# A change to a kernel

A Trainium2 kernel in raw Bass. Each change is traced through the code before it is run; then its result is given, and at the end why.

## The inputs

From the reference program:

~~~python
kernel_name = 'mk_conv_seq_d2_conv_nchw256_r2_7018dc'
~~~

The reference program's inputs, by name, type and shape:

~~~text
x: float32 [4, 128, 32, 32]
L0_conv_W_in1: float32 [512, 128]
L0_conv_conv_w1: float32 [256, 4]
L0_conv_conv_b1: float32 [256]
L0_conv_W_x1: float32 [40, 256]
L0_conv_W_dt1: float32 [256, 8]
L0_conv_b_dt1: float32 [256]
L0_conv_A_log1: float32 [256, 16]
L0_conv_D_skip1: float32 [256]
L0_conv_W_out1: float32 [128, 256]
L0_conv_W_in2: float32 [512, 128]
L0_conv_conv_w2: float32 [256, 4]
L0_conv_conv_b2: float32 [256]
L0_conv_W_x2: float32 [40, 256]
L0_conv_W_dt2: float32 [256, 8]
L0_conv_b_dt2: float32 [256]
L0_conv_A_log2: float32 [256, 16]
L0_conv_D_skip2: float32 [256]
L0_conv_W_out2: float32 [128, 256]
L1_conv_gamma0: float32 [128]
L1_conv_beta0: float32 [128]
L1_conv_w0: float32 [128, 128, 3, 3]
L1_conv_gamma1: float32 [128]
L1_conv_beta1: float32 [128]
L1_conv_w1: float32 [128, 128, 3, 3]
~~~

## The kernel

This version passes the check below. Parts that the changes do not touch are left out, as marked.

~~~python
from contextlib import ExitStack
import concourse.bass as bass
from concourse import mybir
ALU = mybir.AluOpType
ACT = mybir.ActivationFunctionType
AX = mybir.AxisListType
F32 = mybir.dt.float32
BF16 = mybir.dt.bfloat16
F32R = mybir.dt.float32r
NB, C, H, W = 4, 128, 32, 32
HW = H * W
D = C
L = W
E_IN = 2 * D
HALVES = E_IN // 128
NST = 16
RANK = D // 16
VECTORS = 3
KCONV = 4
TOKENS = NB * HW
CHUNK = 512
CSEQ = CHUNK // L
BLOCKS = CHUNK // 128
MAMBAS = 2
CHUNKS_PER_IMAGE = HW // CHUNK
ITEMS_PER_IMAGE = CHUNKS_PER_IMAGE * MAMBAS
ITEMS = NB * ITEMS_PER_IMAGE
LAST = ITEMS * NST
BC = 2 * NST
PARTS = 2
LPAD = KCONV - 1
TAPS = 9
EPS = 1e-5
TILES = NB * 2
# ... lines 35 to 39 left out
PAIRS = 2
# ... lines 41 to 43 left out
TURNED = (1, 3, 6, 7, 10, 13, 14, 15)
PLAIN = tuple(s for s in range(NST) if s not in TURNED)
POOL_C = (0, 1, 2, 3, 7, 8, 10, 12, 14, 15)
DVE_C = tuple(s for s in range(NST) if s not in POOL_C)
B_GROUPS = ((0,), (2,), (4, 5), (8, 9), (11, 12))
# ... lines 49 to 62 left out
PE_DBC = 6
PE_DT = 7
PE_B_TOK = 9
PE_U_TOK = (11, 12)
# ... lines 67 to 70 left out
ACT_B_TOK = 12
ACT_U_TOK = (13, 14)
POOL_U = 8
LATE_SUMS = sum(e < 0 for states in PE_SUMS.values() for e in states)
# ... lines 75 to 81 stand in the diff
LAST_DECAYS = {1: (2, 3), 2: (4, 5), 3: (6,), 4: (7,), 6: (8, 9), 7: (10,), 9: (11, 12), 10: (13,), 12: (14,), 13: (15,)}
LAST_PRODUCTS = {0: (5,), 1: (6,), 3: (7,), 4: (9,), 5: (10,), 7: (12,), 8: (13,), 10: (14,), 12: (15,)}
# ... lines 84 to 90 left out
def ahead(n):
    return LAST - NST + LAST_TURNED[2] if n == LAST - NST + TURNED[2] else n
def is_turned(n):
    return n % NST in (TURNED if n < LAST - NST else LAST_TURNED)
def before_turned(n):
    m = min(n, LAST - NST)
    return before(TURNED, m) + sum(s < n - m for s in LAST_TURNED)
# ... lines 98 to 106 left out
def mamba_conv_kernel(nc, t, out):
    x = t["x"]
    ctx = ExitStack()
    with ctx:
# ... lines 111 to 115 left out
        ident2 = sb("ident2", [128, 64])
        d_diag = [sb(f"d_diag{m}", [128, HALVES, 64]) for m in range(2)]
# ... lines 118 to 125 left out
        XROWS = BC + RANK
# ... lines 127 to 142 left out
        conv_b, b_dt, d_skip = ([vectors[m][:, HALVES * v:HALVES * v + HALVES] for m in range(2)]
# ... lines 144 to 156 left out
        k_raw = [tok[:, n * C * TAPS:(n + 1) * C * TAPS] for n in range(2)]
        k_sign = [tok[:, (4 + n) * C * TAPS // 2:(5 + n) * C * TAPS // 2].bitcast(BF16) for n in range(2)]
# ... lines 159 to 168 left out
        u_tok = sb("u_tok", [128, BLOCKS, E_IN])
        b_tok = [sb(f"b_tok{m}", [128, BLOCKS, NST]) for m in range(2)]
        product = [sb(f"product{j}", [128, BLOCKS, E_IN]) for j in range(PRODUCTS)]
        dbc = sb("dbc", [XROWS, CHUNK])
        wide = sb("wide", [128, len(PLAIN) + NST, CHUNK])
        b_wide, c_wide = wide[:, 0:len(PLAIN), :], wide[:, len(PLAIN):, :]
# ... lines 175 to 182 left out
        nothing = nothing_f.bitcast(F32R)
# ... lines 184 to 191 left out
        banks = ctx.enter_context(nc.psum_tensor("bank", [128, 8, CHUNK], F32))
        bank = [banks[:, i, :] for i in range(8)]
        pair = [banks[:, HALVES * j:HALVES * j + HALVES, :] for j in range(PAIRS)]
        y_sum = banks[:, 4:6, :]
        work = [bank[6], bank[7]]
# ... lines 197 to 205 left out
        load_k = sem("load_k")
# ... lines 207 to 209 left out
        twin_ready = sem("twin_ready")
# ... lines 211 to 213 left out
        k_signed = sem("k_signed")
        k_mm = sem("k_mm")
        k_copied = sem("k_copied")
        k_summed = sem("k_summed")
        k_mean_ready = sem("k_mean_ready")
        setup_mm = sem("setup_mm")
        setup_act = sem("setup_act")
        setup_dve = sem("setup_dve")
# ... lines 222 to 224 left out
        b_tok_mm = sem("b_tok_mm")
# ... lines 226 to 230 left out
        b_tok_ready = sem("b_tok_ready")
        dt_ready = sem("dt_ready")
        u_ready = sem("u_ready")
        dt_far = sem("dt_far")
        u_tok_ready = sem("u_tok_ready")
        product_ready = sem("product_ready")
# ... lines 237 to 239 left out
        b_loaded = [sem(f"b_loaded{q}") for q in range(len(B_GROUPS))]
        c_loaded = [sem(f"c_loaded{q}") for q in range(len(C_GROUPS))]
        plain_decay = sem("plain_decay")
        plain_input = sem("plain_input")
# ... lines 244 to 247 left out
        diag_ready = sem("diag_ready")
# ... lines 249 to 265 left out
        def wait(eng, semaphore, count):
            if count > 0:
                eng.wait_ge(semaphore, count)
# ... lines 269 to 293 left out
        def tile(n):
            return state[:, n % SLOTS, :, :]
        def flat(halves):
            return halves.rearrange("p h n -> p (h n)")
        def over_halves(row):
            return row.unsqueeze(1).to_broadcast([128, HALVES, CHUNK])
# ... lines 300 to 312 left out
        def load_w_x(eng, m):
            w = t[f"L0_conv_W_x{m + 1}"]
            eng.dma_start(w_x_raw[m][0:BC, :], w[RANK:RANK + BC, :]).then_inc(load_small[m], 16)
            eng.dma_start(w_x_raw[m][BC:XROWS, :], w[0:RANK, :]).then_inc(load_small[m], 16)
# ... lines 317 to 320 left out
        def load_w_dt(eng, m):
            eng.wait_ge(zeros, m + 1)
# ... lines 323 to 327 left out
        def load_w_out(eng, m):
            rows = t[f"L0_conv_W_out{m + 1}"].rearrange("c (h i q) -> c i h q", h=HALVES, i=2)
            for i in range(2):
                eng.dma_start(w_out_raw[m][:, 128 * i:128 * i + 128].rearrange("c (h q) -> c h q", h=HALVES),
                              rows[:, i, :, :]).then_inc(load_out[m], 16)
# ... lines 333 to 335 left out
        K_LOADS = 16 * 2
        def tap_groups(m):
            return [("tap", m, [w_tap_raw[m][:, h, k, :] for k in range(KCONV)], 128, (0, 128),
                     w_tap[m][:, h, :, :].rearrange("p k e -> p (k e)")) for h in range(HALVES)]
        def z_group(m):
            return ("z", m, [w_in_raw[m][:, HALVES + h, :] for h in range(HALVES)], 128, (0, 128),
                    w_z[m][:, :, :].rearrange("p i (h q) -> p h i q", h=HALVES))
        def small_groups(m):
            return [("small", m, [vectors_raw[m]], VECTORS * HALVES, (0, 128), vectors[m][:, :]),
                    ("small", m, [w_x_raw[m][:, 128 * h:128 * h + 128] for h in range(HALVES)], XROWS, (0, 128),
                     w_x[m][:, :, :].rearrange("p a e -> p (a e)")),
                    ("small", m, [w_dt_raw[m][:, h, :] for h in range(HALVES)], 128, (BC, XROWS), w_dt[m][BC:, :])]
        def out_group(m):
            return ("out", m, [w_out_raw[m][:, 128 * h:128 * h + 128] for h in range(HALVES)], 128, (0, 128),
                    w_out[m][:, :, :].rearrange("p a e -> p (a e)"))
# ... lines 351 to 376 stand in the diff
            if what == "x":
                src = src.rearrange("p (q l) -> p q l", l=L)
            if what == "z":
                src = src.rearrange("p (h i q) -> p h i q", h=HALVES, i=2)
            eng.wait_ge(setup_mm, g + 1)
            copy(target, src).then_inc(done, 1)
        @block.sync
        def _(sp):
            load_w_in(sp, 0)
            load_w_x(sp, 0)
# ... lines 387 to 401 stand in the diff
                    sp.dma_start(beta[n][:, :], t[f"L1_conv_beta{n}"].rearrange("(p a) -> p a", a=1)).then_inc(load_norm, 16)
            def store_rows(k):
                if k >= 2:
                    for q in range(len(B_GROUPS)):
                        sp.wait_ge(b_loaded[q], 16 * (k - 1))
                    for q in range(len(C_GROUPS)):
                        sp.wait_ge(c_loaded[q], 16 * (k - 1))
                sp.wait_ge(dbc_ready, k + 1)
                sp.dma_start(bc_rows[k % 2], dbc[0:BC, :]).then_inc(rows_stored, 16)
                sp.wait_ge(rows_stored, 16 * (k + 1))
            def spread(wide, first, k, row, count, loaded):
                sp.dma_start(wide[:, first:first + count, :].rearrange("p s n -> p (s n)"),
                             bc_rows[k % 2][row:row + count, :].rearrange("s n -> (s n)").unsqueeze(0)
                             .to_broadcast([128, count * CHUNK])).then_inc(loaded, 16)
            def spread_b(k, q):
                states = B_GROUPS[q]
                if k > 0:
                    sp.wait_ge(plain_input, before_plain(NST * (k - 1) + states[-1] + 1))
                spread(b_wide, PLAIN.index(states[0]), k, states[0], len(states), b_loaded[q])
            def spread_c(k, q):
                if k > 0:
                    for s in C_GROUPS[q]:
                        wait_output(sp, NST * (k - 1) + s)
                spread(c_wide, C_GROUPS[q][0], k, NST + C_GROUPS[q][0], len(C_GROUPS[q]), c_loaded[q])
            for k in range(ITEMS):
# ... lines 427 to 442 left out
                if k % ITEMS_PER_IMAGE == ITEMS_PER_IMAGE - 1:
                    b = k // ITEMS_PER_IMAGE
                    sp.wait_ge(z_mm, 2 * (k + 1))
                    sp.dma_start(res[b], x[b].rearrange("c h w -> c (h w)")).then_inc(load_res[b], 16)
            for n in range(TILES):
                sp.wait_ge(y_ready, n + 1)
                b, half = n // 2, n % 2
                sp.dma_start(out[b].rearrange("c h w -> c (h w)")[:, half * CHUNK:(half + 1) * CHUNK],
                             res_half(n)).then_inc(y_stored, 16)
            sp.wait_ge(y_stored, 16 * TILES)
        @block.gpsimd
        def _(pool):
# ... lines 455 to 461 left out
            pool.memset(ident2[:, :], 0.0).then_inc(consts, 1)
            for i in range(2):
                pool.wait_ge(consts, 4)
                if i > 0:
                    pool.wait_ge(twin_ready, i)
                pool.affine_select(out=ident2[:, :], in_=ident2[:, :], compare_op=ALU.not_equal, fill=1.0,
                                   base=-64 * i, pattern=[[-1, 64]], channel_multiplier=1).then_inc(twin_ready, 1)
            def times_b(n):
# ... lines 470 to 476 stand in the diff
                pool.tensor_tensor(tile(n), u[:, :, :], over_halves(b_wide[:, PLAIN.index(s), :]),
                                   ALU.mult).then_inc(plain_input, 1)
            def times_c(n):
# ... lines 480 to 483 left out
                pool.tensor_tensor(tile(n), tile(n), over_halves(c_wide[:, n % NST, :]),
                                   ALU.mult).then_inc(output_pool, 1)
            def prepare(k, s):
# ... lines 487 to 489 left out
                if s == POOL_U:
                    wait(pool, dt_ready, HALVES * (k + 1))
                    wait(pool, xc_ready, 2 * k + 2)
                    wait(pool, u_tok_mm, 2 * k)
                    wait(pool, plain_input, before_plain(NST * k))
                    if k > 0:
                        pool.tensor_tensor(u[:, :, :], dt[m][:, :, :], xc[m][:, :, :], ALU.mult).then_inc(u_ready, 1)
                    wait(pool, u_ready, k + 1)
                    pool.memset(dt[m][:, :, :].rearrange("p h (q l) -> p (h q) l", l=L)[:, :, 0:1],
                                FAR).then_inc(dt_far, 1)
            def pads():
                wait(pool, plain_input, before_plain(LAST))
                for s in range(COVERED):
                    wait_output(pool, LAST - NST + s)
                for part in range(PARTS):
                    pool.memset(parts[part][:, 0:PART:PADDED], 0.0).then_inc(pads_ready, 1)
# ... lines 506 to 508 left out
            for k in range(-1, ITEMS):
                for s in range(NST):
                    n = NST * k + s
                    times_c(n - 1)
                    for b in POOL_B.get(s, ()):
# ... lines 514 to 518 left out
        def _(act):
            def copy(o, i_):
                return act.activation(o, i_, ACT.Copy)
            load_conv_w(act, 0)
            load_x_tokens(act, 0)
# ... lines 524 to 530 stand in the diff
                act.wait_ge(a_exp, m + 1)
                act.wait_ge(zeros, 5)
# ... lines 533 to 549 stand in the diff
                    act.wait_ge(k_mean_ready, 1)
                    act.activation(k_mean_sq[:, :], k_mean[:, :], ACT.Square).then_inc(k_mean_ready, 1)
            def plain_decays(n):
                if n >= LAST or is_turned(n):
                    return
                k, s = n // NST, n % NST
                wait(act, dt_far, k + 1)
                wait_pair_free(act, n)
                for h in range(HALVES):
                    act.activation(pair[n % PAIRS][:, h, :], dt[k % 2][:, h, :], ACT.Exp,
                                   scale=a_neg[k % 2][:, h, s:s + 1]).then_inc(plain_decay, 1)
            def turned_decays(n):
                if n >= LAST:
                    return
                k, s = n // NST, n % NST
                wait(act, dt_far, k + 1)
                wait_slot_free(act, n)
                for h in range(HALVES):
                    act.activation(tile(n)[:, h, :], dt[k % 2][:, h, :], ACT.Exp,
                                   scale=a_neg[k % 2][:, h, s:s + 1]).then_inc(turned_decay, 1)
# ... lines 570 to 574 left out
            def products(n):
                if n >= LAST:
                    return
                k, s = n // NST, n % NST
                j = before_turned(n)
                wait(act, u_tok_ready, 2 * k + 2)
                wait(act, b_tok_ready, k + 1)
                wait(act, turned_input, j - PRODUCTS + 1)
                for blk in range(BLOCKS):
                    act.activation(product[j % PRODUCTS][:, blk, :], u_tok[:, blk, :], ACT.Identity,
                                   scale=b_tok[k % 2][:, blk, s:s + 1]).then_inc(product_ready, 1)
# ... lines 586 to 590 left out
            def prepare(k, s):
# ... lines 592 to 594 left out
                if s == ACT_XC:
                    act.preload_act_table_set("silu_and_others")
                    wait(act, u_ready, k - 1)
                    for h in range(HALVES):
                        wait(act, taps_mm, 2 * k + h + 1)
                        if k == 0:
                            act.wait_ge(*copied(4))
# ... lines 602 to 607 stand in the diff
                    gates(k)
                    act.preload_act_table_set("exp_and_others")
                if s == ACT_DBC:
                    wait(act, dbc_mm, k + 1)
# ... lines 612 to 618 stand in the diff
                        wait(act, dt_mm, 2 * k + h + 1)
# ... lines 620 to 641 stand in the diff
                    if k == ITEMS - 1:
                        for e in LAST_DECAYS.get(s, ()):
                            decays(NST * k + e)
                        for e in LAST_PRODUCTS.get(s, ()):
                            products(NST * k + e)
                        continue
                    for e in ACT_EARLY.get(s, ()):
# ... lines 649 to 667 stand in the diff
            for layer in range(2):
                act.wait_ge(bn_mv, layer + 1)
                if layer == 0:
                    act.activation(bn_tmp[:, 0:1], mv[:, 1:2], ACT.Sqrt, bias=eps[:, 0:1]).then_inc(bn_std, 1)
                else:
                    act.activation(bn_tmp[:, 0:1], mv[:, 1:2], ACT.Sqrt, bias=eps[:, 0:1],
                                   scale=k_mean_sq[:, 0:1]).then_inc(bn_std, 1)
                act.wait_ge(bn_ready, layer + 1)
                def normalized(n, target):
                    src = res_half(n) if layer == 0 else bank[n][:, :]
                    return act.activation(target, by_row(src), ACT.Relu, bias=bn_b[layer][:, 0:1],
                                          scale=bn_a[layer][:, 0:1])
# ... lines 680 to 688 left out
        def _(dve):
            for m in range(2):
                dve.memset(w_dt_raw[m][:, :, 0:BC], 0.0).then_inc(zeros, 1)
# ... lines 692 to 694 left out
            def scale_taps(m):
                dve.wait_ge(load_taps[m], TAP_LOADS)
                for h in range(HALVES):
                    dve.tensor_tensor(w_tap_raw[m][:, h, :, :],
# ... lines 699 to 709 stand in the diff
                    if g not in BY_ACT:
                        setup_copy(dve, dve.tensor_copy, g, setup_dve)
            def first_u():
# ... lines 713 to 718 stand in the diff
                                  apply_absolute_value=True).then_inc(k_summed, 1)
# ... lines 720 to 734 stand in the diff
                    wait(dve, turned_decay, HALVES * before_turned(n + 1))
                    wait(dve, turned_input, before_turned(n + 1))
                    decay, source = tile(n), pair[n % PAIRS]
                else:
                    wait(dve, plain_input, before_plain(n + 1))
# ... lines 740 to 742 left out
                dve.tensor_tensor_scan(flat(target), flat(decay), flat(source), 0.0,
                                       ALU.mult, ALU.add).then_inc(scanned, 1)
            def times_c(n):
# ... lines 746 to 750 left out
                dve.tensor_tensor(tile(n), pair[n % PAIRS], over_halves(c_wide[:, s, :]),
                                  ALU.mult).then_inc(output_dve, 1)
            def post(k):
# ... lines 754 to 759 left out
                for h in range(HALVES):
                    dve.tensor_tensor(y_gated[b % 2][:, 2 * m + h, :, rows, :].rearrange("p i c e -> p c i e"),
                                      y_sum[:, h, :].rearrange("p (c i e) -> p c i e", i=4, e=2),
                                      gate[m][:, h, :].rearrange("p (c i e) -> p c i e", i=4, e=2),
                                      ALU.mult).then_inc(gated, 1)
            def add_output(k):
# ... lines 766 to 769 left out
                dst = res[b][:, quarter * CHUNK // 2:(quarter + 1) * CHUNK // 2]
                dve.tensor_tensor(dst, dst, work[0][:, 0:CHUNK // 2], ALU.add).then_inc(res_added, 1)
            def add_last(part, late):
                wait(dve, out_mm, outputs_before(ITEMS) + 2 * late + part + 1)
                if part == 0:
                    dve.wait_ge(load_res[NB - 1], 16)
                dst = res_half(2 * (NB - 1) + part)
                dve.tensor_tensor(dst, dst, work[part], ALU.add).then_inc(res_added, 1)
            def statistics(layer, n):
# ... lines 779 to 781 left out
                else:
                    dve.wait_ge(conv_mm, n + 1)
                    src = bank[n][:, :]
                dve.bn_stats(stats[:, n, :], src).then_inc(stat_done, 1)
            for k in range(-1, ITEMS):
                for s in range(NST):
# ... lines 788 to 801 stand in the diff
                        add_last(AT_EARLY_ADD.index(s), 0)
                    if k == ITEMS - 1 and 0 <= s - AT_STATS < 2:
# ... lines 804 to 809 left out
            for part in range(2):
                add_last(part, 1)
                statistics(0, TILES - 2 + part)
            for layer in range(2):
# ... lines 814 to 821 left out
                if layer == 0:
                    dve.wait_ge(load_norm, 16 * 4)
                    dve.tensor_tensor(bn_a[0][:, :], bn_tmp[:, 1:2], gamma[0][:, :], ALU.mult).then_inc(bn_step, 1)
                else:
                    dve.scalar_tensor_tensor(bn_a[1][:, :], bn_tmp[:, 1:2], k_mean[:, 0:1], gamma[1][:, :],
                                             ALU.mult, ALU.mult).then_inc(bn_step, 1)
                dve.wait_ge(bn_step, q + 2)
                dve.wait_ge(bn_mv, layer + 1)
                dve.tensor_tensor(bn_tmp[:, 2:3], mv[:, 0:1], bn_a[layer][:, :], ALU.mult).then_inc(bn_step, 1)
# ... lines 831 to 839 left out
            for n in range(TILES):
                dst = res_half(n)
                dve.wait_ge(conv_mm, TILES + n + 1)
                dve.scalar_tensor_tensor(dst, bank[n][:, :], k_mean[:, 1:2], dst,
                                         ALU.mult, ALU.add).then_inc(y_ready, 1)
        @block.tensor
        def _(pe):
            def target_half(g):
# ... lines 848 to 854 stand in the diff
                    pe.wait_ge(load_x[X_PIECE[which]], 16)
                if what == "tap":
                    pe.wait_ge(taps_ready, HALVES * which + target_half(g) + 1)
                if what == "z":
                    pe.wait_ge(load_taps[which], TAP_LOADS)
                if what == "small":
                    pe.wait_ge(load_small[which], SMALL_LOADS)
                if what == "out":
                    pe.wait_ge(load_out[which], OUT_LOADS)
                for j, src in enumerate(sources):
                    rows = src.shape[0]
# ... lines 866 to 883 stand in the diff
                    pe.wait_ge(k_summed, 2)
                    pe.matmul(work[0][:, 256:258], ones[:, :], k_abs[:, :]).then_inc(k_mm, 1)
            def by_sequence(psum):
                return psum.rearrange("p (q l) -> p q l", l=L)
            def chunk_of(k, first):
                return x_t[:, k // 2 * CSEQ:(k // 2 + 1) * CSEQ, first:first + L]
            def project(k, part):
                if k >= ITEMS:
                    return
                h, tap = part // KCONV, part % KCONV
                if k == 1 and tap == 0:
                    pe.wait_ge(*copied((8, 9)[h]))
# ... lines 896 to 906 stand in the diff
                    mm.then_inc(taps_mm, 1)
            def turn_input(n):
# ... lines 909 to 911 left out
                wait(pe, product_ready, BLOCKS * (j + 1))
                wait_pair_free(pe, n)
                for blk in range(BLOCKS):
                    for h in range(HALVES):
                        mm = pe.transpose(pair[n % PAIRS][:, h, 128 * blk:128 * blk + 128],
                                          product[j % PRODUCTS][:, blk, 128 * h:128 * h + 128], ident[:, :])
                mm.then_inc(turned_input, 1)
            def sum_quarter(b, h, weights, source, first, last):
                rows = slice(64 * b, 64 * b + 64)
                return pe.matmul(y_sum[64 * h:64 * h + 64, b, :], weights[rows, :], source[rows, h, :],
                                 start=first, stop=last)
            def sum_states(n):
                if n < 0:
                    return
                k, m = n // NST, n // NST % 2
# ... lines 927 to 932 stand in the diff
                        sum_quarter(b, h, d_diag[m][:, h, :], xc[m], True, False)
                wait_output(pe, n)
                for b, h in QUARTERS:
                    mm = sum_quarter(b, h, ident2[:, :], tile(n), False, n % NST == NST - 1)
                mm.then_inc(summed, 1)
# ... lines 938 to 942 left out
            def prepare(k, s):
# ... lines 944 to 948 left out
                if s == PE_DBC:
                    if k > 0:
                        wait(pe, gate_ready, 2 * k + 1)
                    if k == 0:
                        pe.wait_ge(*copied(5))
                    for h in range(HALVES):
                        if k == 0:
                            wait(pe, xc_ready, h + 1)
                        mm = pe.matmul(work[0][0:XROWS, :], w_x[m][:, h, :], xc[m][:, h, :],
                                       start=(h == 0), stop=(h == HALVES - 1))
                    mm.then_inc(dbc_mm, 1)
                if s == PE_DT:
                    wait(pe, dbc_ready, k + 1)
                    if k == 0:
                        pe.wait_ge(*copied(6))
                    for h in range(HALVES):
                        if h == 1:
                            wait(pe, gate_ready, 2 * k + 2)
                        pe.matmul(work[h], w_dt[m][BC:, 128 * h:128 * h + 128], dbc[BC:, :]).then_inc(dt_mm, 1)
# ... lines 968 to 986 stand in the diff
                dy, top = q // 3 - 1, ROWS * (n % 2)
                y0, y1 = max(top, -dy), min(top + ROWS, H - dy)
                return slice(y0 - top, y1 - top), slice(H * (n // 2) + y0 + dy, H * (n // 2) + y1 + dy)
            def shifted(part, q):
                first = 1 + q % 3 - 1
                return parts[part][:, first:first + NB * H * PADDED].bitcast(F32R).rearrange(
                    "p (r w) -> p r w", w=PADDED)
            TAP_ORDER = (4, 0, 1, 2, 3, 5, 6, 7, 8)
            def project_out(b, r, place, mambas=range(MAMBAS)):
                wait(pe, gated, HALVES * (ITEMS_PER_IMAGE * b + ITEMS_PER_IMAGE - MAMBAS + mambas[-1] + 1))
                sources = [HALVES * m + h for m in mambas for h in range(HALVES)]
                for g in sources:
                    mm = pe.matmul(place, y_gated[b % 2][:, g, r // 2, :, r % 2], w_out[g // 2][:, g % 2, :],
                                   start=(g == sources[0]), stop=(g == sources[-1]), skip_group_check=True)
                return mm
            def output_piece(k, i):
                if i == 0 and k < ITEMS - 1:
                    wait(pe, dt_ready, HALVES * (k + 1) + 1)
                mm = project_out(k // ITEMS_PER_IMAGE - 1, 2 * (k % ITEMS_PER_IMAGE) + i,
                                 work[0][:, 128 * i:128 * i + 128])
                if i == 1:
                    mm.then_inc(out_mm, 1)
            def early_piece(r):
                if r == 0:
                    wait(pe, res_added, outputs_before(ITEMS))
                mm = project_out(NB - 1, r, work[r // 4][:, 128 * (r % 4):128 * (r % 4) + 128], range(1))
                if r % 4 == 3:
                    mm.then_inc(out_mm, 1)
            pe.wait_ge(identities, 2)
            pe.wait_ge(zeros, 3)
            for _ in range(WARM_UP):
                pe.transpose(work[1][:, 0:128], ident[:, :], ident[:, :])
            for g in GROUPS_FIRST:
                transposes(g)
            pe.wait_ge(*copied(0))
            pe.wait_ge(*copied(1))
            for part in range(KCONV):
                project(0, part)
            for g in GROUPS_AT_TAPS:
                transposes(g)
            pe.wait_ge(*copied(3))
            project_z(0)
            pe.wait_ge(*copied(2))
            for part in range(KCONV, HALVES * KCONV):
                project(0, part)
            for k in range(-1, ITEMS):
                for s in range(NST):
                    n = NST * k + s
                    if k == 0 and s == 0:
                        pe.wait_ge(twin_ready, 2)
# ... lines 1037 to 1045 stand in the diff
                    else:
                        for e in PE_TURNS.get(s, ()):
                            if NST * k + e >= 0:
                                turn_input(NST * k + e)
                    prepare(k + 1, s)
# ... lines 1051 to 1063 stand in the diff
                            output_piece(k, i)
                    if k == ITEMS - 1 and s == PE_LAST_OUT:
                        output_piece(k, 0)
                        output_piece(k, 1)
# ... lines 1068 to 1077 stand in the diff
            wait(pe, res_added, outputs_before(ITEMS) + 2)
            for h in range(HALVES):
                wait(pe, gated, HALVES * (ITEMS - 1) + h + 1)
                for r in range(8):
                    mm = pe.matmul(work[r // 4][:, 128 * (r % 4):128 * (r % 4) + 128],
                                   y_gated[(NB - 1) % 2][:, HALVES + h, r // 2, :, r % 2], w_out[1][:, h, :],
                                   start=(h == 0 and r % 4 == 0), stop=(h == HALVES - 1), skip_group_check=True)
                    if h == HALVES - 1 and r % 4 == 3:
                        mm.then_inc(out_mm, 1)
            pe.wait_ge(k_exact_ready, 2)
            for _ in range(KEEP_WARM):
                pe.matmul(bank[0], k_exact[0][:, 0, :], weights_flat[:, 0:CHUNK], start=True, stop=True,
                          skip_group_check=True)
            pe.wait_ge(pads_ready, PARTS)
            for layer in range(2):
                if layer == 1:
                    pe.wait_ge(nothing_ready, 1)
                    pe.wait_ge(stat_done, 2 * TILES - 1)
                    for _ in range(KEEP_WARM):
                        mm = pe.matmul(bank[TILES - 2], k_exact[0][:, 0, :], nothing, start=False, stop=True,
                                       skip_group_check=True)
                    mm.then_inc(warm_done, 1)
                for n in range(TILES):
                    for part in range(PARTS):
                        g = TILES * layer + n
                        pe.wait_ge((act_hi, act_lo)[part], g + 1)
                        if layer == 1 and part == 0:
                            pe.wait_ge(act_full, g + 1)
                        for q in TAP_ORDER:
                            if n % 2 == 0 and q == TAP_ORDER[-3]:
                                pe.wait_ge((act_hi, act_lo)[part], g + 2)
                            dst, src = tap_regions(n, q)
                            mm = pe.matmul(by_row(bank[n])[:, dst, :], k_exact[layer][:, q, :],
# ... lines 1111 to 1133 left out
~~~

## The check

Each version is built for the chip and then run in the instruction-level simulator with its race detector on. The run must end, and the outputs must be finite and agree with the reference within bounds. A version can fail by a data race, a semaphore race, a deadlock, NaN or inf, wrong values, a read of memory that it has not written, or a refusal by the build. The simulator fills memory that was never written with NaN and refuses most reads of bytes that still belong to an earlier tile. The race detector takes semaphore waits and drains, with what follows from them, as order. Queue order serves between TensorE's matmuls and transposes, except in the row-tile case below; on another engine it does not order a compute instruction's write after an earlier compute instruction's read, whatever the distance. It also counts as data races, when nothing orders them, two engines on one PSUM bank and 32-partition quadrant, reads included; two matmuls from different row tiles of one tiling mode into one bank and quadrant; and two Pool instructions in which different Q7 cores both read or both write the same 16 partitions, the cores being counted from each operand's start partition. A wait on an engine's compute instruction covers its earlier compute instructions. Most reads of SBUF or PSUM bytes last written under another tensor's name are refused, padding included.

## Change 1, to the kernel above

~~~diff
--- before.py
+++ after.py
@@ -75,7 +75,12 @@
 DVE_POST = 4
 DVE_OUT = 13
 POST_INSIDE = True
-AT_KERNELS = (8, 9, 10)
+AT_KERNELS = (1, 2, 3)
+PE_KERNELS = 8
+ACT_KERNELS = 9
+ACT_RATES = 2
+ACT_THIRD = 2
+ACT_DIAGONAL = 3
 LAST_DVE = (5, 15)
 LAST_POST = 5
 LAST_TURNED = tuple(sorted(TURNED + (4, 5, 9, 12)))
@@ -351,26 +356,43 @@
         def x_group(g):
             return ("x", g, [x_tok[:, 4 * g + a, :] for a in range(4)], 128, (0, 128),
                     x_t[:, g * CSEQ:(g + 1) * CSEQ, LPAD:])
-        GROUPS = [x_group(0), *tap_groups(0), z_group(0), *small_groups(0), out_group(0),
-                  *tap_groups(1), z_group(1), *small_groups(1), out_group(1), *(x_group(g) for g in range(1, TOKENS // CHUNK))]
+        GROUPS = [x_group(0), *tap_groups(0), z_group(0), *small_groups(0), x_group(1), *tap_groups(1), z_group(1),
+                  *small_groups(1), out_group(0), out_group(1), *(x_group(g) for g in range(2, TOKENS // CHUNK))]
         NG = len(GROUPS)
-        BY_ACT = (0, 2, 17, 19, 21)
-        GROUPS_FIRST, GROUPS_AT_TAPS, GROUPS_AT_DBC, GROUPS_AT_DT = range(0, 4), range(4, 7), range(7, 8), range(8, 14)
-        GROUPS_AT_B_TOK, GROUPS_AT_U_TOK = range(14, 16), range(16, 18)
-        GROUPS_INSIDE = (range(18, 20), range(20, NG))
-        WEIGHT_GROUPS = NG - (TOKENS // CHUNK - 1)
+        BY_ACT = (0, 2)
+        GROUPS_FIRST, GROUPS_AT_TAPS, GROUPS_AT_DBC = range(0, 4), range(4, 7), range(7, 8)
+        GROUPS_AT_B_TOK, GROUPS_AT_U_TOK, GROUPS_AHEAD = range(8, 11), range(11, 14), range(14, 16)
+        GROUPS_INSIDE = (range(16, 18), range(18, 20), range(20, NG))
+        COPIES_INSIDE = (range(9, 16), range(16, 18), range(18, 20), range(20, NG))
+        WEIGHT_GROUPS = NG - (TOKENS // CHUNK - 2)
         def copied(g):
             mine = [q for q in range(g + 1) if (q in BY_ACT) == (g in BY_ACT)]
             return (setup_act if g in BY_ACT else setup_dve), len(mine)
         X_PIECE = [0, 1] + [2] * (TOKENS // CHUNK - 2)
         QUARTERS = [(0, 0), (1, 1), (0, 1), (1, 0)]
-        EARLY_GROUPS = 16
+        EARLY_GROUPS = 7
+        SHARED = {10: (7, 0), 11: (7, 256), 12: (7, 264), 13: (6, 256), 14: (4, 0), 15: (4, 256)}
         def setup_place(g):
-            return 2 + g % 4 if g < EARLY_GROUPS else 4 + g % 2
+            if g in SHARED:
+                return SHARED[g]
+            if g < EARLY_GROUPS:
+                return 2 + g % 4, 0
+            return 4 + (g % 2 if g < 8 or g > 15 else g - 8), 0
+        def setup_columns(g):
+            first = setup_place(g)[1]
+            return range(first, first + GROUPS[g][3] * len(GROUPS[g][2]))
+        def meet(q, g):
+            a, b = setup_columns(q), setup_columns(g)
+            return setup_place(q)[0] == setup_place(g)[0] and a[0] <= b[-1] and b[0] <= a[-1]
         def z_place(k):
             return bank[0:HALVES] if k == 0 else work
+        def b_tok_place(k):
+            return (work[0] if k == 0 else work[1])[:, 0:BLOCKS * BC]
+        def u_tok_place(k, j):
+            return bank[HALVES + j] if k == 0 else work[1]
         def setup_bank(g):
-            return bank[setup_place(g)]
+            place, first = setup_place(g)
+            return bank[place][:, first:]
         def setup_copy(eng, copy, g, done):
             what, _, sources, cols, (lo, hi), target = GROUPS[g]
             src = setup_bank(g)[lo:hi, 0:cols * len(sources)]
@@ -387,15 +409,15 @@
             load_x_tokens(sp, 1)
             load_w_in(sp, 1)
             load_conv_w(sp, 1)
+            for n in range(2):
+                sp.dma_start(k_raw[n], t[f"L1_conv_w{n}"].rearrange("o i a b -> o (i a b)")).then_inc(load_k, 16)
             load_x_tokens(sp, 2)
-            load_w_out(sp, 0)
             load_w_x(sp, 1)
             load_vectors(sp, 1)
             load_w_dt(sp, 1)
             load_a_log(sp, 1)
+            load_w_out(sp, 0)
             load_w_out(sp, 1)
-            for n in range(2):
-                sp.dma_start(k_raw[n], t[f"L1_conv_w{n}"].rearrange("o i a b -> o (i a b)")).then_inc(load_k, 16)
             def load_norms():
                 for n in range(2):
                     sp.dma_start(gamma[n][:, :], t[f"L1_conv_gamma{n}"].rearrange("(p a) -> p a", a=1)).then_inc(load_norm, 16)
@@ -470,7 +492,11 @@
                 if n >= LAST or is_turned(n):
                     return
                 k, s = n // NST, n % NST
+                if n == 0:
+                    return
                 wait(pool, u_ready, k + 1)
+                if n == PLAIN[1]:
+                    pool.wait_ge(plain_input, 1)
                 group = next(q for q in range(len(B_GROUPS)) if s in B_GROUPS[q])
                 wait(pool, b_loaded[group], 16 * (k + 1))
                 wait_slot_free(pool, n)
@@ -524,7 +550,7 @@
             load_vectors(act, 0)
             load_w_dt(act, 0)
             load_a_log(act, 0)
-            act.preload_act_table_set("silu_and_others")
+            act.preload_act_table_set("exp_and_others")
             def a_log(m):
                 act.wait_ge(load_a[m], 16)
                 act.activation(a_neg[m][:, :, :], a_neg[m][:, :, :], ACT.Exp).then_inc(a_exp, 1)
@@ -533,17 +559,18 @@
                 act.activation(a_neg[m][:, :, :], a_neg[m][:, :, :], ACT.Identity, bias=least[:, 0:1],
                                scale=-1.0).then_inc(a_ready, 1)
                 act.wait_ge(a_ready, m + 1)
-            def kernels(s):
-                if s == AT_KERNELS[0] - 1:
-                    act.wait_ge(load_k, K_LOADS)
-                    for n in range(2):
-                        act.activation(k_sign[n], k_raw[n], ACT.Sign).then_inc(k_signed, 1)
-                if s in AT_KERNELS[:2]:
-                    n = AT_KERNELS.index(s)
-                    act.wait_ge(k_mm, n + 1)
+            def skip_diagonal():
+                act.wait_ge(twin_ready, 2)
+                act.wait_ge(*copied(11))
+                for h in range(HALVES):
+                    act.activation(d_diag[1][:, h, :], ident2[:, :], ACT.Identity,
+                                   scale=d_skip[1][:, h:h + 1]).then_inc(diag_ready, 1)
+            def kernels(k):
+                n = AT_KERNELS.index(k)
+                act.wait_ge(k_mm, n + 1)
+                if n < 2:
                     copy(k_t[n][:, 0:8, :].rearrange("p a e -> p (a e)"), work[0].bitcast(BF16)).then_inc(k_copied, 1)
-                if s == AT_KERNELS[2]:
-                    act.wait_ge(k_mm, 3)
+                else:
                     for n in range(2):
                         copy(k_t[n][:, 8, :], work[0][:, 64 * n:64 * n + 64].bitcast(BF16)).then_inc(k_copied, 1)
                     act.activation(k_mean[:, :], work[0][:, 256:258], ACT.Copy, scale=1.0 / WCOUNT).then_inc(k_mean_ready, 1)
@@ -602,6 +629,9 @@
                         act.activation(xc[m][:, h, :], work[h], ACT.Silu, bias=conv_b[m][:, h:h + 1]).then_inc(xc_ready, 1)
                         if k == 0 and h == 0:
                             gates(0)
+                            act.wait_ge(load_k, K_LOADS)
+                            for n in range(2):
+                                act.activation(k_sign[n], k_raw[n], ACT.Sign).then_inc(k_signed, 1)
                     if k == 0:
                         act.preload_act_table_set("softplus")
                 if s == ACT_GATE and k > 0:
@@ -612,7 +642,8 @@
                     wait(act, rows_stored, 16 * k)
                     copy(dbc[:, :], work[0][0:XROWS, :]).then_inc(dbc_ready, 1)
                 if s == ACT_DT:
-                    act.preload_act_table_set("softplus")
+                    if k > 0:
+                        act.preload_act_table_set("softplus")
                     wait(act, plain_decay, HALVES * len(PLAIN) * (k - 1))
                     wait(act, turned_decay, HALVES * len(TURNED) * (k - 1))
                     for h in range(HALVES):
@@ -620,22 +651,21 @@
                         act.activation(dt[m][:, h, :], work[h], ACT.Softplus, bias=b_dt[m][:, h:h + 1]).then_inc(dt_ready, 1)
                     act.preload_act_table_set("exp_and_others")
                     if k == 0:
-                        a_log(0)
                         plain_decays(0)
-                        a_log(1)
-                if s == ACT_B_TOK:
-                    wait(act, b_tok_mm, k + 1)
-                    wait(act, product_ready, BLOCKS * len(TURNED) * (k - 1))
-                    copy(b_tok[m][:, :, :], work[1][:, 0:BLOCKS * BC].rearrange(
-                        "p (a n) -> p a n", n=BC)[:, :, 0:NST]).then_inc(b_tok_ready, 1)
                 for j in range(2):
                     if s == ACT_U_TOK[j]:
                         wait(act, u_tok_mm, 2 * k + j + 1)
                         wait(act, product_ready, BLOCKS * len(TURNED) * k)
-                        copy(u_tok[:, 2 * j:2 * j + 2, :].rearrange("p a d -> p (a d)"), work[1]).then_inc(u_tok_ready, 1)
+                        copy(u_tok[:, 2 * j:2 * j + 2, :].rearrange("p a d -> p (a d)"),
+                             u_tok_place(k, j)).then_inc(u_tok_ready, 1)
+                if s == (ACT_B_TOK if k > 0 else ACT_U_TOK[1]):
+                    wait(act, b_tok_mm, k + 1)
+                    wait(act, product_ready, BLOCKS * len(TURNED) * (k - 1))
+                    copy(b_tok[m][:, :, :], b_tok_place(k).rearrange(
+                        "p (a n) -> p a n", n=BC)[:, :, 0:NST]).then_inc(b_tok_ready, 1)
             for g in BY_ACT:
-                if g < GROUPS_AT_DT[0]:
-                    setup_copy(act, copy, g, setup_act)
+                setup_copy(act, copy, g, setup_act)
+            a_log(0)
             for k in range(-1, ITEMS):
                 for s in range(NST):
                     n = NST * k + s
@@ -649,19 +679,27 @@
                         if NST * k + e >= 0:
                             products(NST * k + e)
                     for e in ACT_DECAYS.get(s, ()):
-                        if NST * k + e > 0:
+                        if NST * k + e > 0 and NST * k + e != PLAIN[1]:
                             plain_decays(NST * k + e)
                     for e in ACT_TURNED.get(s, ()):
-                        if NST * k + e >= 0:
+                        if NST * k + e > TURNED[0]:
                             turned_decays(NST * k + e)
                     prepare(k + 1, s)
-                    if k == 0 and s < 3:
-                        setup_copy(act, copy, BY_ACT[s - 3], setup_act)
+                    if k == 0 and s == ACT_RATES:
+                        a_log(1)
+                    if k == 0 and s == ACT_DIAGONAL:
+                        skip_diagonal()
+                    if k < 0 and s == NST - 1:
+                        turned_decays(TURNED[0])
+                        plain_decays(PLAIN[1])
+                        products(TURNED[1])
+                    if k == 0 and s == ACT_THIRD:
+                        products(TURNED[2])
                     for e in ACT_PRODUCTS.get(s, ()):
-                        if NST * k + e >= 0:
+                        if NST * k + e > TURNED[2]:
                             products(ahead(NST * k + e))
-                    if k == 0:
-                        kernels(s)
+                    if k in AT_KERNELS and s == ACT_KERNELS:
+                        kernels(k)
             wait(act, plain_input, before_plain(LAST))
             for n in range(2):
                 copy(k_exact[n], k_t[n][:, :, :]).then_inc(k_exact_ready, 1)
@@ -699,11 +737,11 @@
                                       w_in_raw[m][:, h, :].unsqueeze(1).to_broadcast([128, KCONV, 128]),
                                       conv_w[m][:, h, :].unsqueeze(2).to_broadcast([128, KCONV, 128]),
                                       ALU.mult).then_inc(taps_ready, 1)
-            def skip_diagonal(m):
+            def skip_diagonal():
                 dve.wait_ge(twin_ready, 2)
-                dve.wait_ge(*copied(4 if m == 0 else 11))
+                dve.wait_ge(*copied(4))
                 for h in range(HALVES):
-                    dve.tensor_scalar(d_diag[m][:, h, :], ident2[:, :], d_skip[m][:, h:h + 1], None,
+                    dve.tensor_scalar(d_diag[0][:, h, :], ident2[:, :], d_skip[0][:, h:h + 1], None,
                                       ALU.mult).then_inc(diag_ready, 1)
             def copies(groups):
                 for g in groups:
@@ -713,6 +751,10 @@
                 dve.wait_ge(xc_ready, 2)
                 dve.wait_ge(dt_ready, HALVES)
                 dve.tensor_tensor(u[:, :, :], dt[0][:, :, :], xc[0][:, :, :], ALU.mult).then_inc(u_ready, 1)
+            def first_input():
+                dve.wait_ge(b_loaded[0], 16)
+                dve.wait_ge(u_ready, 1)
+                dve.tensor_tensor(tile(0), u[:, :, :], over_halves(b_wide[:, 0, :]), ALU.mult).then_inc(plain_input, 1)
             def magnitudes(n):
                 dve.wait_ge(load_k, K_LOADS)
                 dve.tensor_reduce(k_abs[:, n:n + 1], k_raw[n], AX.X, ALU.add,
@@ -720,15 +762,14 @@
             scale_taps(0)
             copies(GROUPS_FIRST)
             copies(GROUPS_AT_TAPS)
-            skip_diagonal(0)
+            skip_diagonal()
             scale_taps(1)
-            copies(GROUPS_AT_DBC)
             magnitudes(0)
             magnitudes(1)
+            copies(GROUPS_AT_DBC)
             first_u()
-            copies(GROUPS_AT_DT)
-            skip_diagonal(1)
-            copies(GROUPS_AT_B_TOK)
+            copies(GROUPS_AT_B_TOK[:1])
+            first_input()
             def scan(n):
                 s = n % NST
                 if is_turned(n):
@@ -788,14 +829,14 @@
                     n = NST * k + s
                     if k > 0 and s == DVE_POST and not POST_INSIDE:
                         post(k - 1)
-                    if k == 0 and s < 3:
-                        setup_copy(dve, dve.tensor_copy, 16 + 2 * s, setup_dve)
                     if k >= 0:
                         scan(n)
                     if k > 0 and s == (LAST_POST if k == ITEMS - 1 else DVE_POST) and POST_INSIDE:
                         post(k - 1)
                     if k >= 0:
                         times_c(n)
+                    if k == 0 and s < len(COPIES_INSIDE):
+                        copies(COPIES_INSIDE[s])
                     if k >= ITEMS_PER_IMAGE and s == (DVE_LAST_OUT if k == ITEMS - 1 else DVE_OUT):
                         add_output(k)
                     if k == ITEMS - 1 and s in AT_EARLY_ADD:
@@ -848,7 +889,7 @@
                 return sum(GROUPS[q][:2] == GROUPS[g][:2] for q in range(g))
             def transposes(g):
                 what, which, sources, cols, _, _ = GROUPS[g]
-                there = [q for q in range(g) if setup_place(q) == setup_place(g)]
+                there = [q for q in range(g) if meet(q, g)]
                 if there:
                     pe.wait_ge(*copied(there[-1]))
                 if what == "x":
@@ -866,18 +907,16 @@
                     mm = pe.transpose(setup_bank(g)[0:src.shape[1], cols * j:cols * j + rows], src,
                                       ident[0:rows, 0:rows])
                 mm.then_inc(setup_mm, 1)
-            def kernels(s):
-                if s == AT_KERNELS[0]:
-                    pe.wait_ge(dt_ready, HALVES + 1)
-                    pe.wait_ge(k_signed, 2)
-                if s in AT_KERNELS[1:]:
-                    pe.wait_ge(k_copied, s - AT_KERNELS[0])
-                if s in AT_KERNELS[:2]:
-                    taps = k_sign[AT_KERNELS.index(s)].rearrange("p (i q) -> p q i", q=TAPS)
+            def kernels(k):
+                i = AT_KERNELS.index(k)
+                pe.wait_ge(k_signed, 2)
+                pe.wait_ge(dt_ready, HALVES * (k + 1) + 1)
+                if i < 2:
+                    taps = k_sign[i].rearrange("p (i q) -> p q i", q=TAPS)
                     for q in range(8):
                         mm = pe.transpose(work[0][:, 64 * q:64 * q + 64].bitcast(BF16), taps[:, q, :], ident16[:, :])
                     mm.then_inc(k_mm, 1)
-                if s == AT_KERNELS[2]:
+                else:
                     for n in range(2):
                         taps = k_sign[n].rearrange("p (i q) -> p q i", q=TAPS)
                         pe.transpose(work[0][:, 64 * n:64 * n + 64].bitcast(BF16), taps[:, 8, :], ident16[:, :])
@@ -896,11 +935,17 @@
                 if part == 0:
                     wait(pe, dt_ready, HALVES * (k - 1) + 1)
                     wait(pe, res_added, outputs_before(k - 1))
-                    if k == 2:
-                        pe.wait_ge(k_copied, 4)
+                    if k == 1:
+                        pe.wait_ge(b_tok_ready, 1)
+                        pe.wait_ge(*copied(13))
+                    if k - 2 in AT_KERNELS:
+                        pe.wait_ge(k_copied, (1, 2, 4)[AT_KERNELS.index(k - 2)])
+                    if k - 2 == AT_KERNELS[2]:
                         pe.wait_ge(k_mean_ready, 1)
                 if part == KCONV:
                     wait(pe, u_tok_ready, 2 * k)
+                    if k == 1:
+                        pe.wait_ge(*copied(12))
                 mm = pe.matmul(by_sequence(work[h]), w_tap[k % 2][:, h, tap, :], chunk_of(k, tap),
                                start=(tap == 0), stop=(tap == KCONV - 1))
                 if tap == KCONV - 1:
@@ -927,6 +972,8 @@
                 if n % NST == 0:
                     wait(pe, gated, HALVES * k)
                     wait(pe, xc_ready, 2 * k + 2)
+                    if k == 0:
+                        pe.wait_ge(*copied(NG - 1))
                     if k < 2:
                         pe.wait_ge(diag_ready, HALVES * (m + 1))
                     for b, h in QUARTERS:
@@ -968,19 +1015,20 @@
                 if s == PE_B_TOK:
                     wait(pe, dt_ready, HALVES * (k + 1))
                     for blk in range(BLOCKS):
-                        mm = pe.transpose(work[1][:, BC * blk:BC * blk + BC], dbc[0:BC, 128 * blk:128 * blk + 128],
+                        mm = pe.transpose(b_tok_place(k)[:, BC * blk:BC * blk + BC], dbc[0:BC, 128 * blk:128 * blk + 128],
                                           ident[0:BC, 0:BC])
                     mm.then_inc(b_tok_mm, 1)
                 for j in range(2):
                     if s == PE_U_TOK[j]:
                         if j == 0:
                             wait(pe, u_ready, k + 1)
-                            wait(pe, b_tok_ready, k + 1)
-                        else:
+                            if k > 0:
+                                wait(pe, b_tok_ready, k + 1)
+                        elif k > 0:
                             wait(pe, u_tok_ready, 2 * k + 1)
                         for i in range(2):
                             for h in range(HALVES):
-                                mm = pe.transpose(work[1][:, E_IN * i + 128 * h:E_IN * i + 128 * h + 128],
+                                mm = pe.transpose(u_tok_place(k, j)[:, E_IN * i + 128 * h:E_IN * i + 128 * h + 128],
                                                   u[:, h, 128 * (2 * j + i):128 * (2 * j + i) + 128], ident[:, :])
                         mm.then_inc(u_tok_mm, 1)
             def tap_regions(n, q):
@@ -1037,9 +1085,9 @@
                         pe.wait_ge(consts, 4)
                     if k < 0 and s == NST - 1:
                         pe.wait_ge(*copied(EARLY_GROUPS - 1))
-                    if k == 0 and s == 3:
-                        pe.wait_ge(*copied(NG - 2))
-                        pe.wait_ge(*copied(NG - 1))
+                    if k < 0 and s == NST - 1:
+                        for g in GROUPS_AHEAD:
+                            transposes(g)
                     if k == ITEMS - 1:
                         if s + 2 in LAST_TURNED:
                             turn_input(NST * k + s + 2)
@@ -1051,13 +1099,19 @@
                     for e in PE_SUMS.get(s, ()):
                         sum_states(NST * k + e)
                     if k < 0:
-                        for slot, groups in ((PE_DBC, GROUPS_AT_DBC), (PE_DT, GROUPS_AT_DT),
-                                             (PE_B_TOK, GROUPS_AT_B_TOK), (PE_U_TOK[1], GROUPS_AT_U_TOK)):
+                        for slot, groups in ((PE_DBC, GROUPS_AT_DBC), (PE_B_TOK, GROUPS_AT_B_TOK), (PE_U_TOK[1], GROUPS_AT_U_TOK)):
                             if s == slot:
                                 for g in groups:
                                     transposes(g)
-                    if k == 0 and s < 2:
-                        for g in GROUPS_INSIDE[s]:
+                    if k == 0 and s == 0:
+                        for g in GROUPS_INSIDE[0]:
+                            transposes(g)
+                        for part in range(2):
+                            project(1, part)
+                        for g in GROUPS_INSIDE[1]:
+                            transposes(g)
+                    if k == 0 and s == 1:
+                        for g in GROUPS_INSIDE[2]:
                             transposes(g)
                     if ITEMS_PER_IMAGE <= k < ITEMS - 1:
                         for i in PE_OUT.get(s, ()):
@@ -1068,10 +1122,10 @@
                     if k == ITEMS - 1 and s in AT_EARLY_OUT:
                         for r in range(2):
                             early_piece(2 * AT_EARLY_OUT.index(s) + r)
-                    if k == 0:
-                        kernels(s)
+                    if k in AT_KERNELS and s == PE_KERNELS:
+                        kernels(k)
                     for ahead, part in PE_TAPS.get(s, ()):
-                        if k + ahead > 0:
+                        if k + ahead > (0 if k >= 0 else 1):
                             project(k + ahead, part)
             for n in range(LAST - LATE_SUMS, LAST):
                 sum_states(n)
~~~

### Trace

1. Hunks in order.
- Constants: `AT_KERNELS` becomes items (1, 2, 3); new slots `PE_KERNELS` 8, `ACT_KERNELS` 9, `ACT_RATES` 2, `ACT_THIRD` 2, `ACT_DIAGONAL` 3.
- `GROUPS` reordered, `BY_ACT = (0, 2)`, `SHARED` bank and column places, `meet`, `b_tok_place`, `u_tok_place`.
- SP: `k_raw` loads earlier, `load_w_out(sp, 0)` later.
- Pool `times_b`: n = 0 dropped, wait on `plain_input`.
- ScalarE: table preloads, `skip_diagonal` for `d_diag[1]`, `kernels(k)`, Sign moved, `a_log` moved, `b_tok`/`u_tok` copies, first decays and products.
- VectorE: `first_input`, `COPIES_INSIDE`, setup order.
- TensorE: `transposes` uses `meet`; `kernels(k)`; new waits in `project`, `sum_states`; placement of groups 8 to 21.

2. Group numbers. 0 x0; 1, 2 tap0; 3 z0; 4, 5, 6 small0; 7 x1; 8, 9 tap1; 10 z1; 11 vectors1; 12 w_x1; 13 w_dt1; 14 out0; 15 out1; 16 to 21 x2..x7. NG = 22. `copied((8, 9)[h])` and `copied(11)` still name tap1 and vectors1. `copied(g)` for VectorE groups: 1 gives 1, and g ≥ 3 gives g − 1. VectorE copy order is 1, 3, 4, 5, 6, 7, 8, 9..15, 16..21, so the counts agree. `setup_mm` order on TensorE is also 0 to 21: 8-10 at s = 9, 11-13 at s = 12, 14-15 at s = 15, 16-19 at (0,0), 20-21 at (0,1).

3. Places, with XROWS = 32 + 8 = 40.
- g4 bank 2, g5 bank 3, g6 bank 4; g7: `4 + 7 % 2` = bank 5; g8: 4 + 0 = bank 4; g9: bank 5, 512 columns each.
- g10: bank 7, columns 0..255. g11: 6 × 1 columns, bank 7, 256..261. g12: 40 × 2, bank 7, 264..343. g13: bank 6, 256..511.
- g14: bank 4, 0..255. g15: bank 4, 256..511. g16..21 alternate banks 4, 5.
All fit inside 512 columns. Groups 10, 11, 12 write all 128 partitions, so every quadrant of bank 7.

4. What `meet` orders. `there` holds only earlier groups with overlapping columns. g8 waits copied(6), g9 copied(7). g10, g11, g12, g13 have an empty `there`. g14 and g15 wait copied(8); g16 waits copied(15); g17 copied(9). The Trainium skill, page "PSUM — Partial Sum Buffer", states that two engines on one bank and quadrant collide even at disjoint columns, and the check counts that pair as a race. So shared banks must be ordered by other waits.

5. Bank 7 (`work[1]`): are the copies of 10, 11, 12 ordered after all TensorE writes there? VectorE copies them in `COPIES_INSIDE[0]` = range(9, 16), at k = 0, s = 0, after `scan(0)` and `times_c(0)`. Each copy has only `eng.wait_ge(setup_mm, g + 1)`.
- Copy 9 waits `setup_mm` ≥ 10, copy 10 waits ≥ 11: this covers TensorE through the transposes of g10.
- The transposes of g11 and g12 come later, at s = `PE_U_TOK[1]` = 12, into bank 7. They wait `load_small[1]` and nothing from VectorE (step 4).
- So TensorE's writes of g11, g12 do not follow copy 10. The pair is ordered only if copy 10 follows them.

6. What VectorE knows of TensorE before copy 10.
- Copy 8 (`GROUPS_AT_B_TOK[:1]`): `setup_mm` ≥ 9, at s = 9.
- `first_u`: `dt_ready` ≥ 2, which follows `dt_mm`, at s = 7.
- `first_input`: `b_loaded[0]` follows `dbc_ready`, from `dbc_mm` at s = 6; `u_ready` is VectorE's own.
- `scan(0)` takes the plain branch: `plain_input` ≥ 1 is VectorE's own increment now. The decay wait (lines 740 to 742, left out) is met for n = 0 by `plain_decays(0)`, which ScalarE issues at `ACT_DT` for k = 0 after the Softplus. At that point ScalarE has waited `dt_mm` and `dt_far`; Pool's `dt_far` for k = 0 waits `dt_ready`, `xc_ready`, `u_ready`, and `u_tok_mm` ≥ 0, which `wait` skips. `wait_pair_free(act, 0)` is left out; no earlier state holds the pair. This reaches TensorE only to s = 7.
- `times_c(0)`: s = 0 is in `POOL_C`, not `DVE_C`, so state 0's output belongs to Pool. The guard lines 746 to 750 are left out; by the constants VectorE has no work there, and `c_loaded` would lead only to `dbc_mm`.
No printed wait reaches s = 12. Copy 10 reading bank 7 and the transposes of g11, g12 writing bank 7 have no order in either direction.

7. The same pattern again. Copy 11 waits `setup_mm` ≥ 12, and g12 writes bank 7 after that increment without a wait: unordered. Copy 14 waits `setup_mm` ≥ 15; g15 writes bank 4, columns 256..511, having waited only copied(8): unordered with copy 14's read of bank 4. Between g14 and g15 TensorE has no VectorE wait beyond copied(8).

8. Bank 6 (`work[0]`). TensorE writes `b_tok_place(0)` there at s = 9 after `dt_ready` ≥ 2, which covers the Softplus read. g13 is written at s = 12 after the `u_tok` transposes. ScalarE's `b_tok` copy waits `b_tok_mm` ≥ 1 and, earlier in the same slot 14, `u_tok_mm` ≥ 2. That increment comes in `prepare`, before `transposes(11..13)`. So ScalarE's read of bank 6, columns 0..127, is unordered with g13's write at 256..511. Copy 13 on VectorE waits `setup_mm` ≥ 14 only; nothing of ScalarE's after `plain_decays(0)` is known to VectorE, so the two reads of bank 6 (quadrant 1, partitions 32..39) are also unordered.

9. Bank 7 against the Softplus read: g10 follows the `PE_B_TOK` wait `dt_ready` ≥ 2. Closed.

10. `u_tok_place(0, j)` = banks 2, 3. Their last setup groups are 4 and 5, and TensorE waited `copied(6)` at `PE_DT`. Their next use as `pair[1]` comes in `turn_input(1)` after `product_ready`, whose `products` waits `u_tok_ready` ≥ 2. Closed there.

11. `first_input` and `plain_input`: VectorE gives 1; Pool's first increment (n = 2) follows `pool.wait_ge(plain_input, 1)`, so the count has one history. `diag_ready`: ScalarE's increments follow `copied(11)`, which covers VectorE's two earlier ones.

12. Rates. `a_log(0)` now runs before the loop under `exp_and_others`; `a_log(1)` at (0, 2) precedes item 1's decays, and ends in `act.wait_ge(a_ready, m + 1)`.

13. Kernels. `k_raw` and `k_sign` alias `tok`; whether `x_tok` overlaps the earlier load lies in lines left out. TensorE at (k, 8), k = 1..3, waits `dt_ready` ≥ 2(k+1)+1; `project(k+2, 0)` waits `k_copied` 1, 2, 4, matching ScalarE's 1 + 1 + 2 increments. The slots of `PE_TAPS` are left out, so a cycle cannot be tested. `sum_states(0)` waits copied(21), and g20, g21 wait copied(18), copied(19), issued by VectorE at s = 2; the slot of `PE_SUMS` for state 0 is left out.

14. Weighing. The unordered pairs of steps 6 to 8 lack a semaphore path on every schedule, and all fall in the prologue, before any output could go wrong. First met is bank 6 or bank 7 at the transposes of g11 to g13, then bank 4. A deadlock in the unseen slot tables is only possible and would come later. The forecast is a data race as a PSUM bank conflict.

Verdict before the run: it fails with a data race (chance of passing: 7 in 100).

### Result

The version failed with a data race.

~~~text
PsumBankConflict: PSUM bank conflict (core 0): Activation READ(bank) and the earlier PE WRITE(bank) both use PSUM bank 6, partitions 0-31, and nothing orders them: the earlier instruction is PE instruction #78 and engine Activation is only synchronized with PE instructions through #73.
Prior Instruction I-5984 :  PE Matmult out=[dt.float32@bank_set+3456:[[4096, 40], [1, 128]]] in=[dt.float32@ident_set:[[128, 128], [1, 128]], dt.float32@state_set+8408:[[9216, 128], [1, 40]]] start_tensor_calc=True stop_tensor_calc=True is_transpose=True tile_size=(128, 64) tile_position=(0, 0)  update:S[setup_mm]++1
Current Instruction I-2041 : ACT Activation wait:S[b_tok_mm]>=1 out=[dt.float32@b_tok0_set:[[64, 128], [1, 64]]] in=[dt.float32@bank_set+3072:[[4096, 128], [32, 4], [1, 16]], 0, 1, 0] func=ActivationFunctionType.Copy  update:S[b_tok_ready]++1
~~~

## Trying a fix

Step 8 found it: Activation's `b_tok` copy of bank 6, synchronized through PE #73, meets g13's transpose, PE #78. A wait on `b_tok_ready` before g13 orders the copy before g13 and copy 13. Steps 6 and 7 (banks 7 and 4) need each bank's last write awaited.

~~~diff
--- before.py
+++ after.py
@@ -401,5 +401,6 @@
             if what == "z":
                 src = src.rearrange("p (h i q) -> p h i q", h=HALVES, i=2)
-            eng.wait_ge(setup_mm, g + 1)
+            mates = SHARED if g in SHARED else (g,)
+            eng.wait_ge(setup_mm, 1 + max(q for q in mates if setup_place(q)[0] == setup_place(g)[0]))
             copy(target, src).then_inc(done, 1)
         @block.sync
@@ -890,4 +891,6 @@
             def transposes(g):
                 what, which, sources, cols, _, _ = GROUPS[g]
+                if g == 13:
+                    pe.wait_ge(b_tok_ready, 1)
                 there = [q for q in range(g) if meet(q, g)]
                 if there:
~~~

g13 now follows the `b_tok` copy, and copy 13 inherits that order through `setup_mm`. Copies 10 and 11 wait for 13, copy 14 for 16. Copy 15 in the same batch already waited for 16, so VectorE gains no new dependence. ScalarE's `b_tok` copy needs only TensorE work before g11, so no cycle appears. The left-out slot tables and the reuse of `tok` may still hide a second fault. Chance of passing: 66 in 100.

The patched version passed the check.

The run confirms the edits together; neither was tested alone, and the patched version was not run on a chip. It cures the fault and keeps every part of the change. TensorE gives up overlapping `w_dt[1]`'s transposes with the `b_tok` copy. The forecast's "VectorE gains no new dependence" is false: through `setup_mm`, copies 13 to 15 now also follow ScalarE's `b_tok` copy. The slot tables and the `tok` aliasing were left out.

## Why change 1 failed

The rule that decides the case comes from the check and the Trainium skill, page "PSUM — Partial Sum Buffer": two engines on one bank and quadrant must be ordered, even at disjoint columns, reads included. Before the change, setup groups used banks 2 to 5 only, each group starting at column 0, and waited for the copy of the group placed there before. By that page, accesses that overlap in time on a chip raise `PSUM_COLLISION`, and a colliding reader mostly gets wrong data.

The trace in hindsight. Step 8 decided it: it names the pair in the message. Step 14 left bank 6 or bank 7 open as the first report; the message settles bank 6. The other pairs (steps 6, 7 and the two reads in step 8) were not reported, but the patched version orders each. Step 6 rested on left-out lines for the decay wait, `wait_pair_free` and `times_c(0)`. Step 13 left the `tok` aliasing and a slot cycle open; the patched version leaves the kernels code as it was, and it passed the check.

To carry over. When a change packs several outputs into one PSUM bank at different columns, list every engine's access to that bank and quadrant and check that each pair from two different engines is ordered, directly or through other waits; a column-overlap test such as `meet` does not supply that order.
